# A change to a kernel

A Trainium2 kernel in Tile for eight cores. Each change is traced through the code before it is run; then its result is given, and at the end why.

## The inputs

From the reference program:

~~~python
kernel_name = 'mk_xattn_ffn_d1_seqx_r2_0ffeea'
~~~

The reference program's inputs, by name, type and shape, before any split over the cores:

~~~text
x: bfloat16 [4, 1024, 512]
ctx_1024: bfloat16 [4, 1024, 512]
L0_xattn_Wq: bfloat16 [512, 512]
L0_xattn_Wk: bfloat16 [512, 512]
L0_xattn_Wv: bfloat16 [512, 512]
L0_xattn_bv: bfloat16 [512]
L0_xattn_Wo: bfloat16 [512, 512]
L0_xattn_bo: bfloat16 [512]
L0_ffn_controller: bfloat16 [512, 32, 4]
L0_ffn_f1: bfloat16 [512, 32, 4, 32]
L0_ffn_bias: bfloat16 [32, 4, 32]
L0_ffn_f2: bfloat16 [32, 4, 32, 512]
~~~

## The kernel

This version passes the check below. Parts that the changes do not touch are left out, as marked.

~~~python
from collections import deque
import numpy as np
import ml_dtypes
import concourse.bass as bass
from concourse import mybir
from concourse.kernels.custom_comms.operand import get_peer_info
from concourse.libnrt import PhysicalAddress
from concourse.replica_groups import logical_to_physical_core_id
FP32 = mybir.dt.float32
BF16 = mybir.dt.bfloat16
ACT = mybir.ActivationFunctionType
ALU = mybir.AluOpType
AX = mybir.AxisListType
ENG = mybir.EngineType
SCALE = float(1.0 / np.sqrt(32.0))
# ... lines 16 to 18 left out
GROUPS = [list(range(8))]
C_BM = 0
C_REP = C_BM + 128
C_GM = C_REP + 1024
C_IND = C_GM + 256
# ... lines 24 to 30 stand in the diff
        "x": (pair, None, None),
        "ctx_1024": (pair, None, None),
        "L0_xattn_Wk": ("hbm", None),
        "L0_xattn_Wv": ("hbm", None),
        "L0_xattn_bv": ("hbm",),
    }
def _const_table():
    c = np.zeros((128, C_END), np.float32)
# ... lines 39 to 44 stand in the diff
    c[:, C_GM:C_IND] = (p % 8) == (t // 32)
    cc = np.arange(512)[None]
    for b in range(2):
        c[:, C_IND + 512 * b : C_IND + 512 * (b + 1)] = p == 16 * b + cc // 32
    c[:, C_ONE:C_TIE] = 1.0
    c[0, C_TIE:C_BD] = np.tile(np.linspace(0.0, 1e-6, 32, dtype=np.float32), 4)
# ... lines 51 to 64 left out
        for T in range(4):
# ... lines 66 to 69 left out
def kernel(tc, ins, outs):
# ... lines 71 to 75 left out
    bounce = nc.dram_tensor("own_bounce", [128, 8, 512], BF16)
# ... lines 77 to 82 left out
    ):
        clock = {"t": 0.0, "mm": 0}
        def mm_tile(dt=FP32):
            clock["mm"] += 1
            return pp.tile([128, 512], dt, name="mm", tag="mm", bufs=3)
        ident = wp.tile([128, 128], BF16, name="ident")
        cst = wp.tile([128, C_END], BF16, name="cst")
        msk = wp.tile([128, 2, 2, 64], BF16, name="msk")
        x_sb = wp.tile([128, 4, 512], BF16, name="x_sb")
        every = [wp.tile([128, 8, 512], BF16, name="every%d" % u) for u in range(3)]
# ... lines 93 to 95 left out
        woT = wp.tile([128, 4, 512], BF16, name="woT")
# ... lines 97 to 101 left out
        bo = wp.tile([128, 512], BF16, name="bo")
        ctl = wp.tile([128, 4, 128], BF16, name="ctl")
        bia = wp.tile([128, 128], BF16, name="bia")
        hs = nc.scalar.partition_id() % 2
# ... lines 106 to 116 left out
        f1 = wp.tile([128, 4, 4096], BF16, name="f1")
        f2 = wp.tile([128, 32, 512], BF16, name="f2")
        f1v = ins["L0_ffn_f1"].rearrange("(k p) e s f -> p k (e s f)", p=128)
        f2v = ins["L0_ffn_f2"].rearrange("e s f d -> (s f) e d")
        eps_t = wp.tile([128, 1], FP32, name="eps_t")
        nc.vector.memset(eps_t[:], EPS)
        xn = wp.tile([128, 4, 512], BF16, name="xn", tag="D")
        xnT = wp.tile([128, 4, 512], BF16, name="xnT", tag="E")
        QT = wp.tile([128, 4, 512], BF16, name="QT")
        KTs = [wp.tile([128, 2, 2, 512], BF16, name="KT%d" % i) for i in range(2)]
# ... lines 127 to 133 stand in the diff
        yout = wp.tile([128, 4, 512], BF16, name="yout")
        state = {"evac": 0}
        def evac(out_ap, in_ap, eng=None):
            if eng is None:
                state["evac"] += 1
                eng = "v" if state["evac"] % 2 else "s"
            if eng == "v":
                nc.vector.tensor_copy(out=out_ap, in_=in_ap)
            else:
                nc.scalar.copy(out=out_ap, in_=in_ap)
        def transpose8(dst, c0, srcs, eng=None):
            n = len(srcs)
            clock["mm"] += 1
            ps = pp.tile([128, 1024], BF16, name="mm", tag="mm", bufs=3)
            for i, src in enumerate(srcs):
                for k in range(4):
                    nc.tensor.transpose(ps[:, 512 * i + 128 * k : 512 * i + 128 * k + 128], src[:, 128 * k : 128 * k + 128], ident[:])
            evac(
                dst[:, :, c0 : c0 + 128 * n].rearrange("p k (i c) -> p i k c", i=n),
                ps[:, 0 : 512 * n].rearrange("p (i k c) -> p i k c", i=n, k=4), eng,
            )
        def ln_stats(src, Ts):
            n = len(Ts)
            mv = kp.tile([128, n, 2], FP32, name="mv%d" % n)
            for i, T in enumerate(Ts):
                st = kp.tile([128, 6], FP32, name="st", bufs=4)
                nc.vector.bn_stats(out=st[:], in_=src[:, T])
                nc.vector.bn_aggr(out=mv[:, i], in_=st[:])
            rs = kp.tile([128, n], FP32, name="rs%d" % n)
# ... lines 163 to 173 left out
        def q_proj(m, half, eng="v"):
            ps = mm_tile()
            c = slice(256 * half, 256 * half + 256)
            for k in range(4):
                nc.tensor.matmul(ps[:, 0:256], lhsT=wqT[:, k, 128 * m : 128 * m + 128], rhs=xnT[:, k, c], start=k == 0, stop=k == 3)
            evac(QT[:, m, c], ps[:, 0:256], eng)
            yield 0.55, 0.0, False
        def k_proj(m, c, eng=None):
            ps = mm_tile()
            for k in range(4):
                nc.tensor.matmul(
                    ps[:], lhsT=wkT[:, k, 128 * m : 128 * m + 128], rhs=ctxT[:, k, 512 * c : 512 * c + 512],
                    start=k == 0, stop=k == 3,
                )
                if k == 1:
                    yield 0.55, 0.0, True
            evac(KTs[0][:, c, m], ps[:], eng)
            yield 0.55, 0.0, False
        def v_proj(t2):
            ps = mm_tile()
            for u in range(2):
                t = 2 * t2 + u
                for k in range(4):
                    nc.tensor.matmul(
                        ps[:, 256 * u : 256 * u + 256], lhsT=ctxT[:, k, 128 * t : 128 * t + 128], rhs=wvT[:, k],
                        start=k == 0 and u == 0, stop=k == 3, skip_group_check=True,
                    )
                if u == 0:
                    yield 0.6, 0.0, True
            nc.vector.tensor_tensor(
                out=Vs[0][:, 2 * t2 : 2 * t2 + 2, :, 0:32],
                in0=ps[:].rearrange("p (u a c) -> p u a c", u=2, a=8),
# ... lines 206 to 269 stand in the diff
            def step(self):
                before = clock["mm"]
                r = next(self.gen, None)
                if r is None:
                    self.done = True
                    self.hold = None
                    return
                clock["t"] = max(clock["t"], self.ready) + r[0]
                self.ready = clock["t"] + r[1]
                if not r[2]:
                    self.hold = None
                elif self.hold is None:
                    self.hold = before
        def settle(streams, n, but=None):
            for st in streams:
                while st is not but and st.hold is not None and clock["mm"] + n - st.hold > 3:
                    st.step()
# ... lines 287 to 292 left out
        def run_filler(streams, until, heat=False):
            while clock["t"] < until:
# ... lines 295 to 299 left out
                else:
                    if not heat:
                        return
                    heater(min([until] + [st.ready for st in streams if not st.done and st.ready > clock["t"]]), streams)
        def attention(units, dues, streams, after, tail):
            pend = deque()
            pv = {}
# ... lines 307 to 350 stand in the diff
            ends = kp.tile([128, 4], FP32, name="ends", bufs=1)
            flat = recs[:].rearrange("p h m b a -> p (h m b a)")
            nc.vector.tensor_reduce(out=ends[:, 0:1], in_=flat, axis=AX.X, op=ALU.min)
            nc.vector.tensor_reduce(out=ends[:, 1:2], in_=flat, axis=AX.X, op=ALU.max)
# ... lines 355 to 360 left out
            with tc.collective(replica_groups=GROUPS, shared_outs=[flags[:]], sems=1) as cc:
                cc.remote_dma_broadcast_einops(flags[:], good[:], remote_sem=cc.sems[0], repeat="R p f -> S p R f")
                cc.wait_inc(cc.sems[0], 16, acquire=[flags[:]])
        def rows_in_range():
# ... lines 365 to 368 left out
            count = kp.tile([128, 1], mybir.dt.int32, name="count", bufs=1)
            nc.vector.tensor_copy(out=count[:], in_=ps[:, 0:1])
            return count
        def attention_with_max():
            with tc.For_i(0, 4, 1) as T:
# ... lines 374 to 380 stand in the diff
                    for a in range(4):
                        rr = 32 * a
                        ps = pp.tile([128, 1024], FP32, name="s", tag="s", bufs=2)
                        for c in range(2):
# ... lines 385 to 403 left out
                        po = pp.tile([128, 32], FP32, name="pv", tag="pv", bufs=1)
                        for k in range(8):
                            nc.tensor.matmul(
                                po[:], lhsT=prT[:, 128 * k : 128 * k + 128], rhs=Vs[m // 2][:, k, 4 * (m % 2) + a, 0:32],
                                start=k == 0, stop=k == 7,
                            )
                        nc.vector.tensor_scalar(out=at[:, rr : rr + 32], in0=po[:], scalar1=col[:, 3:4], scalar2=None, op0=ALU.mult)
# ... lines 411 to 602 stand in the diff
        def pair_exchange(part):
            K = [t[:, part] for t in KTs]
            V = [t[:, 4 * part : 4 * part + 4] for t in Vs]
            with tc.collective(replica_groups=GROUPS, shared_outs=[K[1], V[1]], sems=2, alternate_barrier_sems=True) as cc:
                for arm in tc.SwitchCoreId([ENG.Pool], n=256):
                    to = route(arm, arm.logical % 8 ^ 1)
                    kw = dict(pid=to.peer_pid, routing_id=to.peer_routing_id, dma_engine_mask=to.peer_dma_mask)
                    cc.remote_dma(K[1], K[0], remote_sem=cc.sems[0], **kw)
                    cc.remote_dma(V[1], V[0], remote_sem=cc.sems[1], **kw)
                for k in (2 * part, 2 * part + 1):
                    nc.gpsimd.memset(f1[0:1, k, 0:1], 0.0)
                    nc.sync.dma_start(out=f1[:, k], in_=f1v[:, k])
                for k in range(4 * part):
                    nc.gpsimd.memset(f2[0:1, 8 * k, 0:1], 0.0)
                    nc.sync.dma_start(out=f2[:, 8 * k : 8 * k + 8], in_=f2v[:, 8 * k : 8 * k + 8])
# ... lines 618 to 642 stand in the diff
                        for r in range(1, 8):
# ... lines 644 to 655 stand in the diff
            hp = nc.gpsimd.partition_id() % 2
            nc.gpsimd.dma_start(out=x_sb[96:128], in_=xv[3, bass.ds(hp, 1)].rearrange("o r T d -> (o r) T d"))
            nc.gpsimd.dma_start(out=ident[:], in_=eye[:, :])
            nc.gpsimd.dma_start(out=bo[:], in_=ins["L0_xattn_bo"][:].unsqueeze(0).broadcast_to([128, 512]))
# ... lines 660 to 667 left out
                nc.tensor.matmul(ps[:], lhsT=warm[:, 0:128], rhs=warm, start=True, stop=True)
            def xn_t(T, eng=None):
                transpose8(xnT, 128 * T, [xn[:, T], xn[:, T + 1]], eng)
            def ln(T):
# ... lines 672 to 679 stand in the diff
            def now(gen):
                for _ in gen:
                    pass
            def piece(cost, f, *a):
                f(*a)
                yield cost, 0.0, False
# ... lines 686 to 691 left out
            dues = deque()
            for due, gen in (
                (1, piece(0.0, pair_exchange, 0)),
                (2, q_proj(1, 0, "v")),
                (4, q_proj(2, 0, "v")),
                (5, piece(0.0, ln, 2)),
# ... lines 698 to 749 stand in the diff
~~~

## The check

Each version is built for the chip and then run in the instruction-level simulator with its race detector on. The run must end, and the outputs must be finite and agree with the reference within bounds. A version can fail by a data race, a semaphore race, a deadlock, NaN or inf, wrong values, a read of memory that it has not written, or a refusal by the build. The simulator fills memory that was never written with NaN and refuses most reads of bytes that still belong to an earlier tile. Tile gives a tile its slot at its first write; tiles of one tag take their slots in the order in which the code first writes them, while other ready work may be reordered; a deadlock over slots is found when the kernel is built. The race detector takes semaphore waits and drains, with what follows from them, as order. Queue order serves between TensorE's matmuls and transposes, except in the row-tile case below; on another engine it does not order a compute instruction's write after an earlier compute instruction's read, whatever the distance. It also counts as data races, when nothing orders them, two engines on one PSUM bank and 32-partition quadrant, reads included; two matmuls from different row tiles of one tiling mode into one bank and quadrant; and two Pool instructions in which different Q7 cores both read or both write the same 16 partitions, the cores being counted from each operand's start partition. A wait on an engine's compute instruction covers its earlier compute instructions. Most reads of SBUF or PSUM bytes last written under another tensor's name are refused, padding included.

## Change 1, to the kernel above

~~~diff
--- before.py
+++ after.py
@@ -24,7 +24,8 @@
 C_ONE = C_IND + 1024
 C_TIE = C_ONE + 128
 C_BD = C_TIE + 128
-C_END = C_BD
+C_HM = C_BD
+C_END = C_HM + 256
 def input_shard_spec():
     pair = ("core_a", "core_b")
     return {
@@ -39,6 +40,8 @@
     p = np.arange(128)[:, None]
     r = np.arange(128)[None]
     c[:, C_BM:C_REP] = (p // 32) == (r % 32) // 8
+    for u in range(2):
+        c[:, C_HM + 128 * u : C_HM + 128 * u + 128] = c[:, C_BM:C_REP] * (r % 8 // 4 == u)
     for q in range(8):
         c[:, C_REP + 128 * q : C_REP + 128 * (q + 1)] = p == 16 * q + 4 * (r // 32) + (r % 32) // 8
     t = np.arange(256)[None]
@@ -127,7 +130,6 @@
         Vs = [wp.tile([128, 8, 8, 33], BF16, name="V%d" % i) for i in range(2)]
         attnT = wp.tile([128, 4, 512], BF16, name="attnT")
         x1 = wp.tile([128, 4, 512], FP32, name="x1")
-        xb = wp.tile([128, 2, 512], FP32, name="xb")
         recs = wp.tile([128, 2, 4, 2, 4], FP32, name="recs")
         x2 = wp.tile([128, 4, 512], BF16, name="x2", tag="D")
         x2T = wp.tile([128, 4, 512], BF16, name="x2T", tag="E")
@@ -206,64 +208,74 @@
                 in1=bv[:].rearrange("p (a c) -> p a c", a=8).unsqueeze(1).broadcast_to([128, 2, 8, 32]), op=ALU.add,
             )
             yield 0.6, 0.0, False
-        def unit_qk(m, half, tp):
-            base = 256 * half
-            off = max(0, 128 * tp - base)
+        def columns(T, tp):
+            return (0 if T else 128 * tp), (128 if T else 256)
+        def key_blocks(T, tp):
+            if not T:
+                return [2 * tp, 2 * tp + 1], 0
+            if not tp:
+                return [0, 1, 2, 3], None
+            return ([4, 5], 0) if T == 2 else ([4, 5, 6, 7], 2)
+        def unit_qk(m, T, tp):
+            lo, hi = columns(T, tp)
             KT = KTs[m // 2]
-            s = [pp.tile([128, 2, 2, 256], FP32, name="s", tag="s", bufs=2) for _ in range(2)]
-            for u in range(2):
+            s = [pp.tile([128, 2, 512 // hi, hi], FP32, name="s", tag="s", bufs=2) for _ in range(2)]
+            for j, t in enumerate(key_blocks(T, tp)[0]):
                 for hd in range(4):
                     r = 32 * hd
-                    t = 2 * tp + u
                     nc.tensor.matmul(
-                        s[hd // 2][:, hd % 2, u, off:256],
+                        s[hd // 2][:, hd % 2, j, lo:hi],
                         lhsT=KT[r : r + 32, t // 4, m % 2, 128 * (t % 4) : 128 * (t % 4) + 128],
-                        rhs=QT[r : r + 32, m, base + off : base + 256],
+                        rhs=QT[r : r + 32, m, 128 * T + lo : 128 * T + hi],
                         start=True, stop=True, tile_position=(r, 0),
                     )
             return s
-        def unit_exp(m, half, tp, hp, s, pt):
-            off = max(0, 128 * tp - 256 * half)
+        def unit_exp(m, T, tp, hp, s, pt):
+            lo, hi = columns(T, tp)
+            n = len(key_blocks(T, tp)[0])
             hs = slice(2 * hp, 2 * hp + 2)
-            nc.scalar.activation(out=pt[:, hs, :, off:256], in_=s[:, :, :, off:256], func=ACT.Exp, scale=SCALE)
-        def unit_mask(m, half, tp, pt):
-            off = 128 * tp - 256 * half
-            if off < 0:
+            nc.scalar.activation(out=pt[:, hs, 0:n, lo:hi], in_=s[:, :, 0:n, lo:hi], func=ACT.Exp, scale=SCALE)
+        def unit_mask(m, T, tp, pt):
+            j = key_blocks(T, tp)[1]
+            if j is None:
                 return
-            eng = nc.vector if (m, half, tp) == (3, 1, 3) else nc.gpsimd
-            eng.memset(pt[:, :, 1, off : off + 64], 0.0)
+            lo = columns(T, tp)[0]
+            eng = nc.vector if (m, T) == (3, 3) else nc.gpsimd
+            eng.memset(pt[:, :, j + 1, lo : lo + 64], 0.0)
             for u in range(2):
-                c = off + 64 * u
+                c = lo + 64 * u
                 eng.tensor_tensor(
-                    out=pt[:, :, u, c : c + 64], in0=pt[:, :, u, c : c + 64],
-                    in1=msk[:, 1 if tp == 0 else 0, u].unsqueeze(1).broadcast_to([128, 4, 64]), op=ALU.mult,
+                    out=pt[:, :, j + u, c : c + 64], in0=pt[:, :, j + u, c : c + 64],
+                    in1=msk[:, 1 if not T and not tp else 0, u].unsqueeze(1).broadcast_to([128, 4, 64]), op=ALU.mult,
                 )
-        def unit_pv(m, half, tp, pt, pv):
-            off = max(0, 128 * tp - 256 * half)
+        def unit_pv(m, T, tp, pt, pv):
             V = Vs[m // 2]
-            nt = 2 * half + 2
-            for u in range(2):
-                t = 2 * tp + u
-                for sb in range(off // 128, 2):
+            ts = key_blocks(T, tp)[0]
+            lo, hi = columns(T, tp)
+            for j, t in enumerate(ts):
+                for c in range(lo, hi, 128):
+                    sb = c // 128
                     for a in range(4):
                         nc.tensor.matmul(
-                            pv[:, sb, a], lhsT=pt[:, a, u, 128 * sb : 128 * sb + 128], rhs=V[:, t, 4 * (m % 2) + a, :],
-                            start=(t == 0 and sb == 0 and a == 0), stop=(u == 1 and tp == min(nt - 1, 2 * half + sb)), skip_group_check=True,
+                            pv[:, sb, a], lhsT=pt[:, a, j, c : c + 128], rhs=V[:, t, 4 * (m % 2) + a, :],
+                            start=(t == 0 and sb == 0 and a == 0), stop=t == 2 * (T + sb) + 1, skip_group_check=True,
                         )
-        def unit_norm(m, half, pv):
-            rec = recs[:, half, m]
-            nc.vector.reciprocal(out=rec, in_=pv[:, :, :, 32])
+        def unit_norm(m, T, pv):
+            n = 1 if T else 2
+            rec = recs[:, T // 2, m, T % 2 : T % 2 + n]
+            nc.vector.reciprocal(out=rec, in_=pv[:, 0:n, :, 32])
             at = kp.tile([128, 2, 128], BF16, name="at")
             nc.vector.tensor_tensor(
-                out=at[:].rearrange("p b (a c) -> p b a c", a=4), in0=pv[:, :, :, 0:32],
-                in1=rec.unsqueeze(3).broadcast_to([128, 2, 4, 32]), op=ALU.mult,
+                out=at[:, 0:n].rearrange("p b (a c) -> p b a c", a=4), in0=pv[:, 0:n, :, 0:32],
+                in1=rec.unsqueeze(3).broadcast_to([128, n, 4, 32]), op=ALU.mult,
             )
             return at
-        def unit_out(m, half, at):
+        def unit_out(m, T, at):
+            n = 1 if T else 2
             ps = mm_tile(BF16)
-            for sb in range(2):
+            for sb in range(n):
                 nc.tensor.transpose(ps[:, 128 * sb : 128 * sb + 128], at[:, sb], ident[:])
-            evac(attnT[:, m, 256 * half : 256 * half + 256], ps[:, 0:256], "v")
+            evac(attnT[:, m, 128 * T : 128 * (T + n)], ps[:, 0 : 128 * n], "v")
         class Stream:
             def __init__(self, gen):
                 self.gen, self.ready, self.hold, self.done = gen, 0.0, None, False
@@ -307,44 +319,44 @@
             late = deque()
             act = 0.0
             def flush():
-                m, half, tp, pt = pend.popleft()
+                m, T, tp, pt = pend.popleft()
                 if tp == 0:
-                    pv[m, half] = pp.tile([128, 2, 4, 33], FP32, name="pv", tag="pv", bufs=1)
-                unit_pv(m, half, tp, pt, pv[m, half])
+                    pv[m, T] = pp.tile([128, 2, 4, 33], FP32, name="pv", tag="pv", bufs=1)
+                unit_pv(m, T, tp, pt, pv[m, T])
                 clock["t"] += 0.3
-                if tp == 2 * half + 1:
-                    late.append((m, half, unit_norm(m, half, pv.pop((m, half)))))
-                    after(m, half)
-            for i, (m, half, tp) in enumerate(units):
+                if tp == 1:
+                    late.append((m, T, unit_norm(m, T, pv.pop((m, T)))))
+            def put(m, T, at):
+                settle(streams, 1)
+                unit_out(m, T, at)
+                clock["t"] += 0.2
+                after(m, T)
+            for i, (m, T, tp) in enumerate(units):
                 while dues and dues[0][0] <= i:
                     st = dues.popleft()[1]
                     while not st.done:
                         settle(streams, 1, st)
                         st.step()
-                pt = kp.tile([128, 4, 2, 256], BF16, name="pt", bufs=3)
-                s = unit_qk(m, half, tp)
+                pt = kp.tile([128, 4, 4, 128] if T else [128, 4, 2, 256], BF16, name="pt", bufs=3)
+                s = unit_qk(m, T, tp)
                 for hp in range(2):
-                    unit_exp(m, half, tp, hp, s[hp], pt)
-                unit_mask(m, half, tp, pt)
-                full = 128 * tp - 256 * half <= 0
+                    unit_exp(m, T, tp, hp, s[hp], pt)
+                unit_mask(m, T, tp, pt)
+                lo, hi = columns(T, tp)
                 clock["t"] = max(clock["t"], act) + 0.4
-                act = clock["t"] + (2.05 if full else 1.2)
+                act = clock["t"] + (2.05 if (hi - lo) * len(key_blocks(T, tp)[0]) == 512 else 1.2)
                 if late:
-                    settle(streams, 1)
-                    unit_out(*late.popleft())
-                    clock["t"] += 0.2
+                    put(*late.popleft())
                 if len(pend) > 1:
                     flush()
-                pend.append((m, half, tp, pt))
-                print(i, clock, act, len(dues))
+                pend.append((m, T, tp, pt))
                 run_filler([st for _, st in dues] + streams, act - 0.3, True)
             while pend or late:
                 out = late.popleft() if late else None
                 if pend:
                     flush()
                 if out:
-                    settle(streams, 1)
-                    unit_out(*out)
+                    put(*out)
                 run_filler(tail if pend or late else [], clock["t"] + 1.0)
         flags = wp.tile([128, 8, 16], BF16, name="flags")
         def share_range_check():
@@ -374,7 +386,7 @@
                 rows = bass.ds(T * 128, 128)
                 hide = kp.tile([128, 1024], BF16, name="hide", tag="inner", bufs=1)
                 nc.sync.dma_start(out=hide[:], in_=causal[bass.ds(h * 128, 128), bass.ds(T * 1024, 1024)])
-                qs = kp.tile([128, 4, 128], BF16, name="qs", tag="perm")
+                qs = kp.tile([128, 4, 128], BF16, name="qs", tag="perm", bufs=1)
                 nc.vector.tensor_copy(out=qs[:], in_=QT[:, :, rows])
                 for m in range(4):
                     at = kp.tile([128, 128], BF16, name="at")
@@ -411,192 +423,248 @@
                     ps = mm_tile(BF16)
                     nc.tensor.transpose(ps[:, 0:128], at[:], ident[:])
                     nc.vector.tensor_copy(out=attnT[:, m, rows], in_=ps[:, 0:128])
-        def ffn_steps(half):
-            T0, c0 = 2 * half, 256 * half
-            Ts = (T0, T0 + 1)
-            if half:
-                sums = [pp.tile([128, 2, 512], FP32, name="s", tag="s", bufs=2)[:, 0] for _ in Ts]
-                for T, ps in zip(Ts, sums):
-                    nc.tensor.matmul(ps, lhsT=ident[:], rhs=x_sb[:, T], start=True, stop=False)
-                    nc.tensor.matmul(ps, lhsT=cst[0:1, C_ONE : C_ONE + 128], rhs=bo[0:1], start=False, stop=False)
-                    for k in range(3):
-                        nc.tensor.matmul(ps, lhsT=attnT[:, k, 128 * T : 128 * T + 128], rhs=woT[:, k], start=False, stop=False)
-                    yield 1.3, (0.0 if T == T0 else 1e9), False
-                for T, ps in zip(Ts, sums):
-                    nc.tensor.matmul(ps, lhsT=attnT[:, 3, 128 * T : 128 * T + 128], rhs=woT[:, 3], start=False, stop=True)
-            for i, T in enumerate(Ts):
-                if half:
-                    src = sums[i]
-                else:
-                    ps = mm_tile()
-                    for k in range(4):
-                        nc.tensor.matmul(ps[:], lhsT=attnT[:, k, 128 * T : 128 * T + 128], rhs=woT[:, k], start=k == 0, stop=k == 3)
-                        if k == 1:
-                            yield 0.6, 0.0, True
-                    src = x1[:, T]
-                    nc.vector.tensor_tensor(out=src, in0=ps[:], in1=xb[:, T], op=ALU.add)
-                st = kp.tile([128, 6], FP32, name="st", bufs=4)
-                nc.vector.bn_stats(out=st[:], in_=src)
-                mv = kp.tile([128, 2], FP32, name="mv1")
-                nc.vector.bn_aggr(out=mv[:], in_=st[:])
-                rs = kp.tile([128, 1], FP32, name="rs1")
-                nc.scalar.activation(out=rs[:], in_=mv[:, 1:2], func=ACT.Ln, bias=eps_t[:])
-                nc.scalar.activation(out=rs[:], in_=rs[:], func=ACT.Exp, scale=-0.5)
-                nc.vector.tensor_scalar(
-                    out=x2[:, T], in0=src, scalar1=mv[:, 0:1], scalar2=rs[:], op0=ALU.subtract, op1=ALU.mult,
-                )
-                if half:
-                    nc.scalar.copy(out=x1[:, T], in_=src)
-                if not half:
-                    yield 0.6, (0.0 if T == T0 else 3.4), False
-            if half:
-                yield 0.55, 2.2, False
-            perm = kp.tile([128, 256], BF16, name="perm")
+        def norm2(T, src):
+            st = kp.tile([128, 6], FP32, name="st", bufs=4)
+            nc.vector.bn_stats(out=st[:], in_=src)
+            mv = kp.tile([128, 2], FP32, name="mv1")
+            nc.vector.bn_aggr(out=mv[:], in_=st[:])
+            rs = kp.tile([128, 1], FP32, name="rs1")
+            nc.scalar.activation(out=rs[:], in_=mv[:, 1:2], func=ACT.Ln, bias=eps_t[:])
+            nc.scalar.activation(out=rs[:], in_=rs[:], func=ACT.Exp, scale=-0.5)
+            nc.vector.tensor_scalar(
+                out=x2[:, T], in0=src, scalar1=mv[:, 0:1], scalar2=rs[:], op0=ALU.subtract, op1=ALU.mult,
+            )
+        def residual(T, ps):
+            nc.tensor.matmul(ps, lhsT=ident[:], rhs=x_sb[:, T], start=True, stop=False)
+            nc.tensor.matmul(ps, lhsT=cst[0:1, C_ONE : C_ONE + 128], rhs=bo[0:1], start=False, stop=False)
+        def project(T, ps, ks):
+            for k in ks:
+                nc.tensor.matmul(ps, lhsT=attnT[:, k, 128 * T : 128 * T + 128], rhs=woT[:, k], start=False, stop=k == 3)
+        def choose(perm, T, n):
+            w = 128 * n
+            lg = mm_tile()
+            for k in range(4):
+                nc.tensor.matmul(lg[:, 0:w], lhsT=ctl[:, k], rhs=x2T[:, k, 128 * T : 128 * T + w], start=k == 0, stop=False)
+            nc.tensor.matmul(lg[:, 0:w], lhsT=cst[:, C_ONE : C_ONE + 128], rhs=cst[:, C_TIE : C_TIE + 128].unsqueeze(1).broadcast_to([128, n, 128]), start=False, stop=True)
+            gmax = kp.tile([128, 8], FP32, name="gmax")
+            lgv = lg[:, 0:w].rearrange("p (g t) -> p g t", t=32)
+            nc.vector.tensor_reduce(out=gmax[:, 0 : 4 * n], in_=lgv, axis=AX.X, op=ALU.max)
+            nc.vector.tensor_tensor(
+                out=perm[:, 0:w].rearrange("p (g t) -> p g t", t=32), in0=lgv,
+                in1=gmax[:, 0 : 4 * n].unsqueeze(2).broadcast_to([128, 4 * n, 32]), op=ALU.is_equal,
+            )
+        def turn(permT, perm, n):
+            ps = mm_tile(BF16)
+            for u in range(n):
+                nc.tensor.transpose(ps[:, 128 * u : 128 * u + 128], perm[:, 128 * u : 128 * u + 128], ident[:])
+            nc.vector.tensor_copy(out=permT[:, 0:n], in_=ps[:, 0 : 128 * n].rearrange("p (u c) -> p u c", u=n))
+        def dispatch(pss, permT, T, gs):
+            for k in range(4):
+                for a, g in enumerate(gs):
+                    r = 32 * (g % 4)
+                    nc.tensor.matmul(
+                        pss[a][:, 128 * k : 128 * k + 128], lhsT=x2[r : r + 32, T + g // 4, 128 * k : 128 * k + 128],
+                        rhs=permT[r : r + 32, g // 4], start=True, stop=True, tile_position=(r, 0),
+                    )
+        def experts2(pss, inner, q):
+            for v, ps in enumerate(pss):
+                for a in range(4):
+                    e = 4 * (q + v) + a
+                    nc.tensor.matmul(ps[32 * a : 32 * a + 32], lhsT=inner[:, e], rhs=f2[:, e], start=True, stop=True, tile_position=(0, 32 * a))
+        made = set()
+        shared = {}
+        def wait_for(key):
+            while key not in made:
+                yield 0.0, 0.5, False
+        def ffn_steps():
+            for T in range(2):
+                ps = mm_tile()
+                residual(T, ps[:])
+                project(T, ps[:], (0, 1))
+                yield 0.9, 0.0, True
+                project(T, ps[:], (2, 3))
+                nc.vector.tensor_copy(out=x1[:, T], in_=ps[:])
+                norm2(T, x1[:, T])
+                yield 0.55, (0.0 if T == 0 else 3.4), False
+            perm = kp.tile([128, 256], BF16, name="perm", bufs=1)
             permT = kp.tile([128, 2, 128], BF16, name="permT", bufs=1)
-            def choose(i, n):
-                w = 128 * n
-                lg = mm_tile()
-                for k in range(4):
-                    nc.tensor.matmul(
-                        lg[:, 0:w], lhsT=ctl[:, k], rhs=x2T[:, k, c0 + 128 * i : c0 + 128 * i + w], start=k == 0, stop=False,
-                    )
-                nc.tensor.matmul(lg[:, 0:w], lhsT=cst[:, C_ONE : C_ONE + 128], rhs=cst[:, C_TIE : C_TIE + 128].unsqueeze(1).broadcast_to([128, n, 128]), start=False, stop=True)
-                gmax = kp.tile([128, 8], FP32, name="gmax")
-                lgv = lg[:, 0:w].rearrange("p (g t) -> p g t", t=32)
-                nc.vector.tensor_reduce(out=gmax[:, 0 : 4 * n], in_=lgv, axis=AX.X, op=ALU.max)
-                nc.vector.tensor_tensor(
-                    out=perm[:, 128 * i : 128 * i + w].rearrange("p (g t) -> p g t", t=32), in0=lgv,
-                    in1=gmax[:, 0 : 4 * n].unsqueeze(2).broadcast_to([128, 4 * n, 32]), op=ALU.is_equal,
-                )
-            def turn(i, n):
-                ps = mm_tile(BF16)
-                for u in range(n):
-                    nc.tensor.transpose(ps[:, 128 * u : 128 * u + 128], perm[:, 128 * (i + u) : 128 * (i + u) + 128], ident[:])
-                nc.vector.tensor_copy(out=permT[:, i : i + n], in_=ps[:, 0 : 128 * n].rearrange("p (u c) -> p u c", u=n))
-            if half:
-                transpose8(x2T, 128 * T0, [x2[:, T0]], "s")
-                yield 0.35, 0.7, False
-                choose(0, 1)
-                yield 0.6, 0.3, False
-                transpose8(x2T, 128 * T0 + 128, [x2[:, T0 + 1]], "s")
-                yield 0.35, 0.7, False
-                turn(0, 1)
-                choose(1, 1)
-                yield 0.7, 0.2, False
-            else:
-                transpose8(x2T, 128 * T0, [x2[:, T] for T in Ts], "v")
-                yield 0.6, 0.8, False
-                choose(0, 2)
-                yield 0.7, 1.0, False
-                turn(0, 2)
-                yield 0.2, 0.5, False
-            pm = wp.tile([128, 8, 256], BF16, name="pm") if half else None
-            def combine_matrix(q2):
-                ps = mm_tile()
-                for v in range(2):
-                    q = 2 * q2 + v
-                    nc.tensor.matmul(
-                        ps[:, 256 * v : 256 * v + 256], lhsT=cst[:, C_REP + 128 * q : C_REP + 128 * q + 128], rhs=perm[:],
-                        start=True, stop=True,
-                    )
-                nc.vector.tensor_tensor(
-                    out=pm[:, 2 * q2 : 2 * q2 + 2], in0=ps[:].rearrange("p (v c) -> p v c", v=2),
-                    in1=cst[:, C_GM : C_GM + 256].unsqueeze(1).broadcast_to([128, 2, 256]), op=ALU.mult,
-                )
+            transpose8(x2T, 0, [x2[:, T] for T in range(2)], "v")
+            yield 0.6, 0.8, False
+            choose(perm, 0, 2)
+            yield 0.7, 1.0, False
+            turn(permT, perm, 2)
+            yield 0.2, 0.5, False
             disp = wp.tile([128, 8, 4, 128], BF16, name="disp", tag="C")
             for g in range(0, 8, 2):
-                if half:
-                    if g == 4:
-                        turn(1, 1)
-                        combine_matrix(0)
-                        combine_matrix(1)
-                    big = pp.tile([128, 2, 512], FP32, name="s", tag="s", bufs=2)
-                    pss = [big[:, 0], big[:, 1]]
-                else:
-                    pss = [mm_tile()[:], mm_tile()[:]]
-                for k in range(4):
-                    for a in range(2):
-                        r = 32 * ((g + a) % 4)
-                        nc.tensor.matmul(
-                            pss[a][:, 128 * k : 128 * k + 128], lhsT=x2[r : r + 32, T0 + g // 4, 128 * k : 128 * k + 128],
-                            rhs=permT[r : r + 32, g // 4], start=True, stop=True, tile_position=(r, 0),
-                        )
-                if half:
-                    evac(disp[:, g : g + 2].rearrange("p a k c -> p a (k c)"), big[:], "v" if g == 2 else "s")
-                    if g > 2:
-                        combine_matrix(g // 2)
-                else:
-                    for a in range(2):
-                        evac(disp[:, g + a].rearrange("p k c -> p (k c)"), pss[a], "v")
-                yield 0.5, (0.3 if half else 0.6), False
+                pss = [mm_tile()[:], mm_tile()[:]]
+                dispatch(pss, permT, 0, (g, g + 1))
+                for a in range(2):
+                    evac(disp[:, g + a].rearrange("p k c -> p (k c)"), pss[a], "v")
+                yield 0.5, 0.6, False
             inner = kp.tile([128, 32, 32], BF16, name="inner", bufs=1)
             for b in range(2):
                 ps = mm_tile()
                 for e in range(16):
+                    ee = 16 * b + e
                     for k in range(4):
-                        ee = 16 * b + e
                         nc.tensor.matmul(
                             ps[:, 32 * e : 32 * e + 32], lhsT=f1[:, k, 128 * ee : 128 * ee + 128],
                             rhs=disp[:, :, k, 4 * ee : 4 * ee + 4].rearrange("p g s -> p s g"), start=(e == 0 and k == 0), stop=False, skip_group_check=True,
                         )
-                    if e % 4 == 3 and (half == 0 or e == 7):
-                        yield 0.35, 0.0, True
+                    if e % 4 == 3:
+                        yield 0.4, 0.0, True
                 nc.tensor.matmul(ps[:], lhsT=bia[:], rhs=cst[:, C_IND + 512 * b : C_IND + 512 * b + 512], start=False, stop=True, skip_group_check=True)
                 nc.vector.scalar_tensor_tensor(
                     out=inner[:, 16 * b : 16 * b + 16].rearrange("p (a e) c -> p a (e c)", a=4),
                     in0=ps[:].rearrange("p (a c) -> p a c", a=4), scalar=0.0,
                     in1=cst[:, C_BM:C_REP].unsqueeze(1).broadcast_to([128, 4, 128]), op0=ALU.max, op1=ALU.mult,
                 )
-                yield 0.35, (1.3 if b else 0.0), False
+                yield 0.3, (1.3 if b else 0.0), False
+            made.add("first 0")
+            inter = wp.tile([128, 8, 512], BF16, name="inter")
+            for q in range(0, 8, 2):
+                pss = [mm_tile()[:], mm_tile()[:]]
+                experts2(pss, inner, q)
+                for v in range(2):
+                    evac(inter[:, q + v], pss[v], "v")
+                if q % 4:
+                    nc.sync.dma_start(
+                        out=bounce[:].rearrange("(q c) g d -> (c g) q d", q=8)[:, q - 2 : q + 2], in_=inter[:, q - 2 : q + 2],
+                    )
+                yield 0.7, 0.7, False
+            made.add("second 0")
+            sets = wp.tile([128, 8, 512], BF16, name="sets", tag="S")
+            for i in range(2):
+                nc.sync.dma_start(out=sets[64 * i : 64 * i + 64], in_=bounce[64 * i : 64 * i + 64])
+            yield 0.0, 6.5, False
+            for T in range(2):
+                ps = mm_tile()
+                for j in range(4):
+                    nc.tensor.matmul(
+                        ps[32 * j : 32 * j + 32], lhsT=perm[:, 128 * T + 32 * j : 128 * T + 32 * j + 32], rhs=sets[:, 4 * T + j],
+                        start=True, stop=True, tile_position=(0, 32 * j),
+                    )
+                nc.vector.tensor_tensor(out=yout[:, T], in0=ps[:], in1=x1[:, T], op=ALU.add)
+                yield 0.5, 0.0, False
+        def tile_steps(T):
+            u, last = T - 2, T == 3
+            if last:
+                ps = pp.tile([128, 2, 512], FP32, name="s", tag="s", bufs=2)[:, 0]
+                residual(T, ps)
+                project(T, ps, range(3))
+                yield 1.3, 1e9, False
+                project(T, ps, (3,))
+                norm2(T, ps)
+                nc.scalar.copy(out=x1[:, T], in_=ps)
+                yield 0.3, 2.4, False
+            else:
+                ps = mm_tile()
+                residual(T, ps[:])
+                project(T, ps[:], (0, 1))
+                yield 0.9, 0.0, True
+                project(T, ps[:], (2, 3))
+                nc.vector.tensor_copy(out=x1[:, T], in_=ps[:])
+                norm2(T, x1[:, T])
+                yield 0.55, 3.4, False
+            perm = kp.tile([128, 128], BF16, name="perm%d" % T, bufs=1)
+            permT = kp.tile([128, 1, 128], BF16, name="permT%d" % T, bufs=1)
+            transpose8(x2T, 128 * T, [x2[:, T]], "s" if last else "v")
+            yield 0.3, 0.7, False
+            choose(perm, T, 1)
+            yield 0.4, 0.7, False
+            turn(permT, perm, 1)
+            yield 0.1, 0.5, False
+            if not last:
+                yield from wait_for("first 0")
+                shared["disp"] = wp.tile([128, 8, 4, 128], BF16, name="disp", tag="C")
+                made.add("disp")
+            else:
+                yield from wait_for("disp")
+            disp = shared["disp"][:, 4 * u : 4 * u + 4]
+            if last:
+                pss = [mm_tile()[:], mm_tile()[:]]
+                pss += [pp.tile([128, 2, 512], FP32, name="s", tag="s", bufs=2)[:, 0] for _ in range(2)]
+                dispatch(pss, permT, T, range(4))
+                for a in range(4):
+                    evac(disp[:, a].rearrange("p k c -> p (k c)"), pss[a], "sv"[a % 2])
+                yield 0.4, 0.0, False
+            else:
+                for g in range(0, 4, 2):
+                    pss = [mm_tile()[:], mm_tile()[:]]
+                    dispatch(pss, permT, T, (g, g + 1))
+                    for a in range(2):
+                        evac(disp[:, g + a].rearrange("p k c -> p (k c)"), pss[a], "v")
+                    yield 0.5, 0.6, False
+            pm = wp.tile([128, 8, 128], BF16, name="pm%d" % T)
+            def combine_matrix(q4):
+                ps = mm_tile()
+                for v in range(4):
+                    q = 4 * q4 + v
+                    nc.tensor.matmul(
+                        ps[:, 128 * v : 128 * v + 128], lhsT=cst[:, C_REP + 128 * q : C_REP + 128 * q + 128], rhs=perm[:],
+                        start=True, stop=True,
+                    )
+                nc.vector.tensor_tensor(
+                    out=pm[:, 4 * q4 : 4 * q4 + 4], in0=ps[:].rearrange("p (v c) -> p v c", v=4),
+                    in1=cst[:, C_GM + 128 * u : C_GM + 128 * u + 128].unsqueeze(1).broadcast_to([128, 4, 128]), op=ALU.mult,
+                )
+            for q4 in range(2):
+                combine_matrix(q4)
+                yield 0.3, (0.5 if q4 else 0.0), False
+            if last:
+                yield from wait_for("second 2")
+            else:
+                yield from wait_for("second 0")
+            inner = kp.tile([128, 32, 32], BF16, name="inner", bufs=1)
+            g0 = 4 * u
+            for b in range(2):
+                ps = mm_tile()
+                for e in range(16):
+                    ee = 16 * b + e
+                    for k in range(4):
+                        nc.tensor.matmul(
+                            ps[:, 32 * e : 32 * e + 32].rearrange("p (s g) -> p s g", g=8)[:, :, g0 : g0 + 4],
+                            lhsT=f1[:, k, 128 * ee : 128 * ee + 128], rhs=disp[:, :, k, 4 * ee : 4 * ee + 4].rearrange("p g s -> p s g"),
+                            start=(e == 0 and k == 0), stop=False, skip_group_check=True,
+                        )
+                    if e % 4 == 3 and not last:
+                        yield 0.4, 0.0, True
+                nc.tensor.matmul(ps[:], lhsT=bia[:], rhs=cst[:, C_IND + 512 * b : C_IND + 512 * b + 512], start=False, stop=True, skip_group_check=True)
+                nc.vector.scalar_tensor_tensor(
+                    out=inner[:, 16 * b : 16 * b + 16].rearrange("p (a e) c -> p a (e c)", a=4),
+                    in0=ps[:].rearrange("p (a c) -> p a c", a=4), scalar=0.0,
+                    in1=cst[:, C_HM + 128 * u : C_HM + 128 * u + 128].unsqueeze(1).broadcast_to([128, 4, 128]), op0=ALU.max, op1=ALU.mult,
+                )
+                yield (1.6 if last else 0.2), (0.9 if b else 0.0), False
+            made.add("first %d" % T)
+            if last:
+                yield from wait_for("all 2")
             inter = wp.tile([128, 8, 512], BF16, name="inter")
             sums = []
-            def combine(u, qs):
-                if len(sums) <= u:
+            def combine(qs):
+                if not sums:
                     sums.append(mm_tile())
                 for q in qs:
-                        nc.tensor.matmul(sums[u][:], lhsT=pm[:, q, 128 * u : 128 * u + 128], rhs=inter[:, q], start=q == 0, stop=q == 7)
+                    nc.tensor.matmul(sums[0][:], lhsT=pm[:, q], rhs=inter[:, q], start=q == 0, stop=q == 7)
             for q in range(0, 8, 2):
-                if half:
-                    big = pp.tile([128, 2, 512], FP32, name="s", tag="s", bufs=2)
-                    pss = [big[:, 0], big[:, 1]]
+                if last:
+                    both = pp.tile([128, 2, 512], FP32, name="s", tag="s", bufs=2)
+                    experts2([both[:, 0], both[:, 1]], inner, q)
+                    evac(inter[:, q : q + 2], both[:], "sv"[q // 2 % 2])
+                    if q > 2:
+                        combine((q - 4, q - 3))
+                    yield 0.8, 0.0, True
                 else:
                     pss = [mm_tile()[:], mm_tile()[:]]
-                for v in range(2):
-                    for a in range(4):
-                        e = 4 * (q + v) + a
-                        nc.tensor.matmul(
-                            pss[v][32 * a : 32 * a + 32], lhsT=inner[:, e], rhs=f2[:, e], start=True, stop=True, tile_position=(0, 32 * a),
-                        )
-                if half:
-                    evac(inter[:, q : q + 2], big[:], "sv"[q // 2 % 2])
-                else:
+                    experts2(pss, inner, q)
                     for v in range(2):
                         evac(inter[:, q + v], pss[v], "vs"[v])
-                    if q % 4:
-                        nc.sync.dma_start(
-                            out=bounce[:].rearrange("(q c) g d -> (c g) q d", q=8)[:, q - 2 : q + 2], in_=inter[:, q - 2 : q + 2],
-                        )
-                if half and q > 2:
-                    combine(0, (q - 4, q - 3))
-                yield 0.8, (0.0 if half else 0.4), half == 1
-            if not half:
-                sets = wp.tile([128, 8, 512], BF16, name="sets", tag="S")
-                for i in range(2):
-                    nc.sync.dma_start(out=sets[64 * i : 64 * i + 64], in_=bounce[64 * i : 64 * i + 64])
-                yield 0.0, 6.5, False
-            for u in range(2):
-                if half:
-                    combine(u, range(4 if u == 0 else 0, 8))
-                    ps = sums[u]
-                else:
-                    ps = mm_tile()
-                    for j in range(4):
-                        nc.tensor.matmul(
-                            ps[32 * j : 32 * j + 32], lhsT=perm[:, 128 * u + 32 * j : 128 * u + 32 * j + 32], rhs=sets[:, 4 * u + j],
-                            start=True, stop=True, tile_position=(0, 32 * j),
-                        )
-                nc.vector.tensor_tensor(out=yout[:, T0 + u], in0=ps[:], in1=x1[:, T0 + u], op=ALU.add)
-                yield 0.5, 0.0, False
+                    yield 0.7, 0.7, False
+            made.add("second %d" % T)
+            combine(range(4 if last else 0, 8))
+            nc.vector.tensor_tensor(out=yout[:, T], in0=sums[0][:], in1=x1[:, T], op=ALU.add)
+            yield 2.1, 0.0, False
+            made.add("all %d" % T)
         def route(arm, r):
             phys = logical_to_physical_core_id(arm.logical - arm.logical % 8 + r, arm.node_id_4)
             return get_peer_info(arm.pa, PhysicalAddress.from_phys(phys, node_id=arm.node_id_4))
@@ -618,25 +686,19 @@
                 cc.wait_inc(cc.sems[0], 16, acquire=[K[1]])
                 cc.wait_inc(cc.sems[1], 16, acquire=[V[1]])
         ov = out.rearrange("b (T j two r) d -> T j r b two d", T=4, j=4, two=2, r=32)
-        def gather(half):
-            if not half:
-                every[3:] = [wp.tile([128, 8, 512], BF16, name="every3", tag="S")]
-            slots = every[2 * half : 2 * half + 2]
-            with tc.collective(replica_groups=GROUPS, shared_outs=[e[:] for e in slots], sems=2, alternate_barrier_sems=True) as cc:
-                for u in range(2):
-                    src = yout[:, 2 * half + u]
+        def gather(Ts):
+            slots = [every[T % 3] for T in Ts]
+            with tc.collective(replica_groups=GROUPS, shared_outs=[e[:] for e in slots], sems=len(Ts), alternate_barrier_sems=True) as cc:
+                for u, T in enumerate(Ts):
                     all8 = slots[u]
                     for arm in tc.SwitchCoreId([ENG.Pool], n=256):
                         me = arm.logical % 8
                         if me:
                             to = route(arm, 0)
                             cc.remote_dma(
-                                all8[:, me], src, remote_sem=cc.sems[u],
+                                all8[:, me], yout[:, T], remote_sem=cc.sems[u],
                                 pid=to.peer_pid, routing_id=to.peer_routing_id, dma_engine_mask=to.peer_dma_mask,
                             )
-                            if not half:
-                                nc.gpsimd.memset(all8[:], 0.0)
-                                nc.gpsimd.memset(every[2 + u][:], 0.0)
                             continue
                         cc.wait_entry_barrier(synchronizes=[all8[:]])
                         total = 0
@@ -644,12 +706,12 @@
                             phys = logical_to_physical_core_id(arm.logical + r, arm.node_id_4)
                             frm = PhysicalAddress.from_phys(phys, node_id=arm.node_id_4)
                             total += bin(get_peer_info(frm, arm.pa).peer_dma_mask).count("1")
-                        nc.gpsimd.tensor_copy(out=all8[:, 0], in_=src)
+                        nc.gpsimd.tensor_copy(out=all8[:, 0], in_=yout[:, T])
                         cc.wait_inc(cc.sems[u], total, acquire=[all8[:]])
                     for j in range(4):
                         for w in range(2):
                             nc.sync.dma_start(
-                                out=ov[2 * half + u, j, :, :, w],
+                                out=ov[T, j, :, :, w],
                                 in_=all8[32 * j : 32 * j + 32].rearrange("p (b two) d -> p b two d", two=2)[:, :, w],
                             )
         with tc.manual_schedule(engines={ENG.PE, ENG.Pool}):
@@ -672,8 +734,6 @@
                 mv, rs = ln_stats(x_sb, (T, T + 1))
                 ln_apply(xn, x_sb, (T, T + 1), mv, rs)
             ln(0)
-            for T in range(2):
-                nc.gpsimd.tensor_tensor(out=xb[:, T], in0=x_sb[:, T], in1=bo[:], op=ALU.add)
             nc.gpsimd.dma_start(out=cst[:], in_=consts[:, :])
             nc.gpsimd.dma_start(out=ctl[:], in_=ins["L0_ffn_controller"].rearrange("(k p) e s -> p k (e s)", p=128))
             nc.gpsimd.dma_start(out=bia[0:32], in_=ins["L0_ffn_bias"].rearrange("e s f -> e (s f)"))
@@ -698,52 +758,55 @@
                 (6, q_proj(3, 0, "v")),
                 (8, piece(0.6, xn_t, 2, "v")),
                 (8, q_proj(0, 1, "v")),
-                (10, k_proj(0, 1, "v")),
-                (11, k_proj(1, 1, "v")),
-                (12, v_proj(2)),
-                (12, v_proj(3)),
-                (12, piece(0.0, pair_exchange, 1)),
-                (12, q_proj(1, 1, "v")),
-                (16, q_proj(2, 1, "v")),
-                (20, q_proj(3, 1, "v")),
+                (9, k_proj(0, 1, "v")),
+                (10, k_proj(1, 1, "v")),
+                (10, v_proj(2)),
+                (10, v_proj(3)),
+                (10, piece(0.0, pair_exchange, 1)),
+                (10, q_proj(1, 1, "v")),
+                (12, q_proj(2, 1, "v")),
+                (14, q_proj(3, 1, "v")),
             ):
                 dues.append((due, Stream(gen)))
-            units = [(m, 0, tp) for m in range(4) for tp in range(2)] + [(m, 1, tp) for m in range(4) for tp in range(4)]
-            small = Stream(ffn_steps(0))
-            small.ready = 1e9
-            def after(m, half):
-                if (m, half) == (3, 0):
-                    print("SMALL", clock)
-                    small.ready = clock["t"] + 2.0
-            big = Stream(ffn_steps(1))
-            attention(units, dues, [small], after, [big])
+            units = [(m, T, tp) for T in (0, 2, 3) for m in range(4) for tp in range(2)]
+            small, mid, big = Stream(ffn_steps()), Stream(tile_steps(2)), Stream(tile_steps(3))
+            small.ready = mid.ready = 1e9
+            def after(m, T):
+                if m == 3 and T < 3:
+                    (mid if T else small).ready = clock["t"] + 0.6
+            def clear(i):
+                nc.vector.memset(every[i // 2][:, 4 * (i % 2) : 4 * (i % 2) + 4], 0.0)
+            attention(units, dues, [small, mid], after, [big])
             big.ready = clock["t"]
-            print("ATT", clock)
-            sent, count = False, None
-            n = 0
+            print("ATT", clock, made, small.done, mid.done)
+            streams = [big, mid, small]
+            sent, count = [], None
             while not big.done:
-                if small.done or big.ready <= clock["t"] + 0.05:
-                    settle([small], 2)
-                    big.step()
-                    n += 1
-                elif small.ready <= clock["t"] + 0.05:
-                    settle([big], 2)
-                    small.step()
+                for st in streams:
+                    if not st.done and st.ready <= clock["t"] + 0.05:
+                        settle(streams, 4, st)
+                        st.step()
+                        break
                 else:
-                    clock["t"] = min(big.ready, small.ready)
-                if n >= 6 and small.done and not sent:
-                    sent = True
+                    clock["t"] = min(st.ready for st in streams if not st.done)
+                if small.done and not sent:
+                    sent.append(0)
+                    gather((0, 1))
                     share_range_check()
-                    gather(0)
-                if n >= 16 and sent and count is None:
+                if mid.done and sent == [0]:
+                    sent.append(2)
+                    gather((2,))
                     count = rows_in_range()
-            print("END", clock, n, small.done, sent)
-            assert sent and count is not None
-            gather(1)
+            print("END", clock, sent)
+            assert len(sent) == 2
+            gather((3,))
             safe = nc.values_load(count[0:1, 0:1], min_val=0, max_val=128)
             with tc.If(safe < 128, preferred_fallthrough_block=False):
                 attention_with_max()
-                for half in range(2):
-                    for _ in ffn_steps(half):
+                for gen in (ffn_steps(), tile_steps(2)):
+                    for _ in gen:
                         pass
-                    gather(half)
+                gather((0, 1))
+                for _ in tile_steps(3):
+                    pass
+                gather((2, 3))
~~~

### Trace

1. The hunks in order:
 - Constants: adds `C_HM` (256 columns) and raises `C_END`.
 - `_const_table`: fills `C_HM` from `C_BM` and a half mask.
 - Persistent tiles: `xb` removed.
 - Attention: units become `(m, T, tp)` with T in 0, 2, 3; `s`, `pt`, `pv`, `recs` and `attnT` are indexed anew.
 - `attention`: `put` calls `after`; a `print` goes.
 - Fallback: `qs` gets `bufs=1`.
 - FFN: `ffn_steps` serves tiles 0, 1; `tile_steps(T)` serves 2, 3, with `made`/`shared` and tags "C", "inner", "inter", "mm", "s".
 - `gather(Ts)`: slots `every[T % 3]`, `sems=len(Ts)`; `every3` and both `nc.gpsimd.memset` lines removed.
 - Prologue: the Pool adds into `xb` removed.
 - Driver: new dues, three streams, new gather order, a new `clear(i)`.

2. Constants. `C_BM` is filled one line before `C_HM` reads it. `r % 8 // 4 == u` selects slots g in 4u..4u+3 of each 8-column group, which matches `p (s g)` with g=8. The growth is 512 bytes per partition in `cst`, while `xb` gave back 4096 bytes. Every remaining read of the residual goes through `residual`, so no printed reader of `xb` is left.

3. Does attention cover the right keys and columns? T=0, tp=0: keys 0,1, columns 0:256. T=0, tp=1: keys 2,3, columns 128:256. T=2: keys 0..3, then 4,5 with lo=0. T=3: 0..3, then 4..7, masked from j=2, which is keys 6,7. `stop=t == 2 * (T + sb) + 1` gives 1 and 3 for T=0, 5 for T=2, 7 for T=3. The `s` tile is [128,2,2,256] or [128,2,4,128], 4096 bytes either way, so two banks. For T=2, tp=1 only `0:n` with n=2 is exponentiated and read. Coverage holds.

4. Do the dues arrive in time? Unit 8 is (0,2,0) and needs QT(0, half 1), due 8. Unit 9 is (0,2,1) and needs KT c=1, m=0, due 9. Unit 11 needs k_proj(1,1), due 10; unit 12 needs q_proj(2,1), due 12; unit 13 needs the partner keys from `pair_exchange(1)`, due 10; unit 14 needs q_proj(3,1), due 14. PV of unit 9 is flushed at i=11, after v_proj(2) at 10. Each write precedes its read.

5. Tail. At i=23, `pend` holds (2,3,1),(3,3,0); the flush puts (2,3) in `late`. After the loop, (3,3,0) is flushed, then `put(2,3)` writes `attnT` k=2, then `big` projects k 0..2 and yields 1e9. The fourth k follows only after `put(3,3)`. `pv` with one slot has its norm read before the next tp=0 tile. Closed.

6. Could the single-slot tags lock? `inner` of tile 2 is created after `second 0`, and tile 3's after `second 2`, each when the previous reads are already emitted. Tile 2's `disp` follows `first 0`. The third `inter` follows `all 2`. `wait_for` yields False, so it leaves no hold that `settle` would spin on. `settle(streams, 4, st)` drives the other holders to a release before a step. Tile 3's dispatch takes two "mm" and two "s" slots, the earlier "s" tile having been read by `nc.scalar.copy`. No cycle is visible.

7. Row tiles: `dispatch` puts each g, hence each row position, in its own `pss[a]`, with separate "mm" or "s" banks. `experts2` uses different column tiles on different 32-partition quadrants of one bank, which the Trainium skill's PSUM page allows. In tile 2's first layer the strided output covers four of each eight columns; bits were cleared by e=0,k=0, so the bias matmul over all 512 columns adds on the written half and overwrites the other; `C_HM` then zeroes that other half. Finite values result.

8. `gather`. The final copies sit outside the `SwitchCoreId` arms:
 `nc.sync.dma_start(out=ov[T, j, :, :, w], in_=all8[32 * j : 32 * j + 32]...)`.
 Every core therefore reads all of `all8`, 8 groups of 512. Who writes it on each core? On me=0: `nc.gpsimd.tensor_copy(out=all8[:, 0], ...)`, then `wait_inc(cc.sems[u], total, acquire=[all8[:]])` for groups 1..7. On me=1..7: `cc.remote_dma(all8[:, me], ...)` with `route(arm, 0)`, whose destination is core 0, then `continue`. No local write remains.

9. Before the change the same arm, at half 0, ran `nc.gpsimd.memset(all8[:], 0.0)` and `nc.gpsimd.memset(every[2 + u][:], 0.0)`: u=0,1 covered `every[0]`, `every[2]`, `every[1]`, `every[3]`, all four slots. Both lines are deleted. Is there a replacement? `def clear(i): nc.vector.memset(every[i // 2]...)` with i=0..5 would cover three tiles by halves. Its callers: the dues tuple has `pair_exchange`, `ln`, `xn_t` and projections; `after` only sets `ready`; the driver loop calls `gather`, `share_range_check` and `rows_in_range`. `clear` has no call, and as a new local name it cannot be called by an unchanged left-out line.

10. Could a left-out line write them? Lines 93 to 95 and 660 to 667 are not printed; a warm-up buffer may live there, but `warm` is read as at most 512 columns, far from three tiles of 4096. The old memsets covered each whole slot. On the printed lines, core 1 in `gather((0, 1))` reads `every[0]` with nothing written there.

11. Reuse of `every[0]` by T=3: core 0's own output DMA of T=0 reads the slot before it is refilled, and the barrier names it in `synchronizes=[all8[:]]`. How the barrier is built is not printed; it is not needed for the finding.

12. Weighing. The attention and FFN rewrite closes on its indices. The deleted memsets with an uncalled `clear` leave cores 1 to 7 sending unwritten SBUF bytes to `out`, on every schedule, at the first gather. The forecast is a read of never-written memory.

Verdict before the run: it reads memory that it has not written, or goes out of bounds (chance of passing: 7 in 100).

### Result

The version read memory that it had not written, or went out of bounds.

~~~text
concourse.bass_interp.WorkerFailure: Worker process crashed during simulation: 8 (exit code 1)
Worker 8 raised RuntimeError: Attempt to read data for sbuf tensor every0_109 (id: 10) accessed memory that's uninitialized
~~~

## Trying a fix

Step 9 already found this fault. The message names `every0_109`, which is `every[0]`, the slot of T=0: with both Pool memsets deleted and `clear` uncalled, a worker's output DMA reads it. `every[1]` and `every[2]` lack a writer alike, so all six halves need one before `gather((0, 1))`.

~~~diff
--- before.py
+++ after.py
@@ -773,4 +773,6 @@
             small.ready = mid.ready = 1e9
             def after(m, T):
+                if T < 3 and m + 2 * T < 6:
+                    clear(m + 2 * T)
                 if m == 3 and T < 3:
                     (mid if T else small).ready = clock["t"] + 0.6
~~~

`after` runs once per pair (m, T): T=0 gives i=0..3 and T=2 gives 4 and 5, so three slots are filled before any gather. The clock and the PE and Pool order stay as they were. On core 0 the zeros now precede the peers' writes, which the entry barrier must order through `shared_outs`. The larger risk is a fault of the new FFN streams or the new gather order that the crash hid. Chance of passing: 76 in 100.

The patched version passed the check.

The run confirms that six halves, each cleared once on every core, are enough for the check; it was not run on a chip. The patch cures the fault and keeps the helper on the Vector engine. The cause's "before `gather((0, 1))`" is too early for `every[2]`, whose first printed reader is `gather((2,))`. Core 0's zeros are all overwritten; a memset in the arm of the other cores would spare them.

## Why change 1 failed

The rule is the stated check: memory that was never written must as a rule not be read. Before the change, the two Pool memsets in the arm of the seven other cores gave the slots a defined value, zero, ahead of the output copies that every core runs after the join. The code shows those bytes going to `out` on the seven cores. Whether their outputs are used is not printed, so harm on a chip is unclear.

The trace in hindsight. Steps 8 and 9 decided it, and they hold in the code. Step 6 holds too: the `inner` of tile 3 follows `wait_for("second 2")`, and its `inter`, the third, follows `wait_for("all 2")`. Step 10 rested on left-out lines; the message settles that they did not write all the bytes read from `every[0]`. How the barrier of step 11 is built stays unprinted, but the patched version passed with the clears on core 0 ahead of the peers' writes and with `every[0]` used again for T=3.

To carry over. When a change deletes initialising writes and adds a helper to replace them, look for the helper's call, and check which cores still read the buffer outside the per-core arms.
